# A change to a kernel

A Trainium2 kernel in raw Bass. Each change is traced through the code before it is run; then its result is given, and at the end why.

## The inputs

From the reference program:

~~~python
kernel_name = 'mk_perceiver_d1_seqx_r8_c4ef7a'
~~~

The reference program's inputs, by name, type and shape:

~~~text
x: float32 [32, 64, 128]
ctx_1024: float32 [32, 128, 128]
mask_SxS2_ik0: int32 [64, 128]
L0_xattn_Wq: float32 [128, 128]
L0_xattn_bq: float32 [128]
L0_xattn_Wk: float32 [128, 128]
L0_xattn_bk: float32 [128]
L0_xattn_Wv: float32 [128, 128]
L0_xattn_bv: float32 [128]
L0_xattn_Wo: float32 [128, 128]
L0_xattn_bo: float32 [128]
L0_attn_A: float32 [32]
L0_attn_Wb: float32 [128, 32]
L0_attn_bb: float32 [32]
L0_attn_Wc: float32 [32, 128]
L0_attn_bc: float32 [128]
L0_attn_Wd: float32 [128, 128]
L0_attn_bd: float32 [128]
L0_attn_Wdelta: float32 [128, 32]
L0_attn_bdelta: float32 [32]
L0_ffn_routers: float32 [4, 128, 16]
L0_ffn_W1: float32 [16, 128, 512]
L0_ffn_W2: float32 [16, 512, 128]
~~~

## The kernel

This version passes the check below. Parts that the changes do not touch are left out, as marked.

~~~python
from contextlib import ExitStack
import concourse.bass as bass
from concourse import mybir
P = 128
F32 = mybir.dt.float32
BF16 = mybir.dt.bfloat16
I32 = mybir.dt.int32
ACT = mybir.ActivationFunctionType
ALU = mybir.AluOpType
AX = mybir.AxisListType.X
EPS = 1e-5
MASKED = -1e30
HEADS = 16
def ds(start, size):
    return bass.ds(start, size)
def perceiver_block(nc, x, ctx, mask, Wq, bq, Wk, bk, Wv, bv, Wo, bo, A, Wb, bb, Wc, bc, Wd, bd,
                    Wdelta, bdelta, routers, W1, W2, out):
    B, S, D = x.shape
# ... lines 19 to 21 left out
    L, _, E = routers.shape
    FF = W1.shape[2]
    N = B * S
    NT = N // P
# ... lines 26 to 29 left out
    PIECES = NT + E - 1
    PC = 32
    FC = FF // P
    FIRST = 4
    ADDED = NT - 6
    PARTS = [(0, 4), (4, 7), (7, 10), (10, 13), (13, 16)]
    HALVES = [(0, 8), (8, 16)]
    assert D == P and T == P and S * 2 == P and NG == 4 and E == 16 and L % 2 == 0
# ... lines 38 to 43 stand in the diff
    out_rows = out.rearrange("b s d -> (b s) d")
    out_t = out_rows.rearrange("(t p) d -> p t d", p=P)
    def col(v):
        return v.rearrange("(n a) -> n a", a=1)
    with ExitStack() as stack:
        def sb(name, shape, dt=F32):
            return stack.enter_context(nc.sbuf_tensor(name, shape, dt))
        def sem(name):
            return stack.enter_context(nc.semaphore(name))
        banks = [stack.enter_context(nc.psum_tensor(f"bank{i}", [P, 512], F32)) for i in range(8)]
        wq, wk, wv, wo, wd = (sb(n, [P, D]) for n in ("wq", "wk", "wv", "wo", "wd"))
# ... lines 55 to 61 stand in the diff
        bdl4, bb4, a4 = sb("bdl4", [P, 1]), sb("bb4", [P, 1]), sb("a4", [P, 1])
        a_tmp = sb("a_tmp", [P, 4])
        ident = sb("ident", [P, P])
# ... lines 65 to 76 left out
        iota_j = sb("iota_j", [P, PC])
# ... lines 78 to 80 left out
        sorted_pos = sb("sorted_pos", [P, NT])
# ... lines 82 to 84 left out
        cur = sb("cur", [P, NT, D])
        curT = sb("curT", [P, N])
# ... lines 87 to 97 left out
        bvr2 = sb("bvr2", [P, BT * D])
        vm = sb("vm", [P, 3, BT * 4, 160])
        nmax = sb("nmax", [P, 4, 4])
        pp = sb("pp", [P, 4, 512])
        ppT = sb("ppT", [P, 4, 512])
# ... lines 103 to 106 left out
        ex, eq, nth, rk = (sb(n, [P, 256]) for n in ("ex", "eq", "nth", "rk"))
        ohb = sb("ohb", [P, 256], BF16)
        nmx, mx, sm, place, hop, counts, ends, shift = (
            sb(n, [P, 16]) for n in ("nmx", "mx", "sm", "place", "hop", "counts", "ends", "shift"))
# ... lines 111 to 118 stand in the diff
        vals = sb("vals", [P, NT, 2], BF16)
# ... lines 120 to 128 stand in the diff
        pcmp = sb("pcmp", [1, PC, E - 1])
        pexp, pexp_tile = sb("pexp", [1, PC]), sb("pexp_tile", [1, PC])
        piece_expert = sb("piece_expert", [1, PC], I32)
# ... lines 132 to 147 stand in the diff
        scored = [sem(f"scored{r}") for r in range(4)]
        x2_gathered = [sem(f"x2_gathered{t}") for t in range(NT)]
        gathered = [sem(f"gathered{t}") for t in range(NT)]
# ... lines 151 to 154 left out
        later_weights = [
            (wdl[:], Wdelta), (wb[:], Wb), (wd[:], Wd), (rt[:], routers.rearrange("l d e -> d l e")),
# ... lines 157 to 161 left out
        W_LATER = 16 * len(later_weights)
        assert len(later_weights) <= 3 * (NT - 4)
        def each_tile(body):
            for t in range(NT):
                body(t, t % 2, first=t == 0, last=t == NT - 1)
        def parts(r):
            return HALVES if r == 0 else PARTS
        def nth_part(r, b):
            return b + 1 + (0 if r == 0 else len(HALVES) + (r - 1) * len(PARTS))
        def nth_placed(r, b):
# ... lines 172 to 179 stand in the diff
            return [b for b, (a, z) in enumerate(PARTS) if z - 1 == tile]
        def piece_steps(step):
            for i in range(PIECES + 2):
# ... lines 183 to 187 left out
        def wait_alone(eng, which, value):
            eng.wait_ge(which, value)
            eng.sem_inc(s["waited_alone"], 1)
# ... lines 191 to 194 left out
        def _(sp):
            sp.dma_start(xs[:, 0:FIRST, :], x_t[:, 0:FIRST, :]).then_inc(s["x_first_loaded"], 16)
            def load_ctx(t, u, first, last):
                if t >= 2:
                    wait_alone(sp, s["tr_done"], t - 1)
                sp.dma_start(cx[:, u, :, :], ctx_t[:, ds(t * BT, BT), :]).then_inc(ctx_loaded[u], 16)
            def clear_region(e):
                sp.dma_start(region[e * N:(e + 1) * N, :].rearrange("(p k n) d -> p k (n d)", p=P, k=4),
                             zero_rows[:].unsqueeze(1).broadcast_to([P, 4, 4 * ROW])) \
                    .then_inc(s["region_cleared"], 16)
            load_ctx(0, 0, True, False)
            for dst, src in attention_weights:
                sp.dma_start(dst, src).then_inc(s["w_loaded"], 16)
            load_ctx(1, 1, True, False)
            sp.dma_start(xs[:, FIRST:NT, :], x_t[:, FIRST:NT, :]).then_inc(s["x_loaded"], 16)
            for t in range(2, NT):
# ... lines 211 to 217 stand in the diff
                for dst, src in later_weights[3 * (t - 4):3 * (t - 3)] if t >= 4 else []:
                    sp.dma_start(dst, src).then_inc(s["later_loaded"], 16)
            sp.wait_ge(s["zeros_ready"], 1)
            sp.wait_ge(s["x_updated"], NT)
            for e in range(E - 4):
                clear_region(e)
            sp.wait_ge(s["x2_ready"], 4)
            sp.dma_start(out_t, xs[:]).then_inc(s["x2_stored"], 16)
            sp.wait_ge(s["xT_mm"], NT)
            for e in range(E - 4, E):
                clear_region(e)
            sp.wait_ge(s["x2_stored"], 16)
        @block.gpsimd
        def _(pool):
            g = nc.gpsimd
            g.memset(ident[:], 0.0)
# ... lines 234 to 284 left out
            def tile_of(t):
# ... lines 286 to 291 left out
            def add_out_bias(t):
                pool.wait_ge(s["xln_ready"], t + 1)
                g.tensor_tensor(tile_of(t), tile_of(t), bor[:], ALU.add).then_inc(s["xo_ready"], 1)
# ... lines 295 to 310 left out
            queries(1, 1)
            pool.wait_ge(s["rstd_ready"], 2)
            xln_tile(3, 1)
# ... lines 314 to 325 stand in the diff
            pool.wait_ge(s["ids_ready"], 1)
            def scatter_rows(r):
                for b, (a, z) in enumerate(parts(r)):
                    pool.wait_ge(s["place_ready"], nth_placed(r, b))
                    for t in range(a, z):
                        g.indirect_dma_start(
                            out=region,
                            out_offset=bass.IndirectOffsetOnAxis(ap=place_i[:, t:t + 1], axis=0),
                            in_=yrows[(r + 1) % 2][:, t, :], in_offset=None).then_inc(s["scattered"], 16)
            def gather_rows(layer):
                for t in range(NT):
                    if t == 0 and layer == 0:
                        pool.wait_ge(s["source_ready"], 1)
                        pool.wait_ge(s["rows_stored"], 16)
                    elif t == 0:
                        pool.wait_ge(s["source_ready"], 2 * layer)
                        pool.wait_ge(s["scattered"], layer * 16 * NT)
                    elif t >= 4:
                        if t == 4 and layer > 0:
                            pool.wait_ge(s["source_ready"], 2 * layer + 1)
                        pool.wait_ge(s["xT_mm"], layer * NT + t - 3)
                    g.indirect_dma_start(
                        out=xin[:, t, :], out_offset=None, in_=token_rows if layer == 0 else region,
                        in_offset=bass.IndirectOffsetOnAxis(ap=source_i[:, t:t + 1], axis=0)) \
                        .then_inc(gathered[t], 16)
            def carry_ids(layer):
                for t in range(NT):
# ... lines 353 to 359 stand in the diff
                for t in range(NT):
                    pool.wait_ge(gathered[t], L * 16)
                g.tensor_copy(token_i[:], xin[:, :, ID]).then_inc(s["token_ready"], 1)
                pool.wait_ge(s["token_ready"], 1)
                pool.wait_ge(s["x2_stored"], 16)
                for t in range(ADDED, NT):
                    pool.wait_ge(s["y_ready"], (L - 1) * PIECES + t)
                    g.indirect_dma_start(
                        out=yrows[0][:, t, 0:D], out_offset=None, in_=out_rows,
                        in_offset=bass.IndirectOffsetOnAxis(ap=token_i[:, t:t + 1], axis=0)) \
                        .then_inc(x2_gathered[t], 16)
                for t in range(ADDED):
                    pool.wait_ge(s["out_row"], t + 1)
                    g.indirect_dma_start(
                        out=out_rows, out_offset=bass.IndirectOffsetOnAxis(ap=token_i[:, t:t + 1], axis=0),
                        in_=yrows[0][:, t, 0:D], in_offset=None, compute_op=ALU.add).then_inc(s["out_scattered"], 16)
                for t in range(ADDED, NT):
                    pool.wait_ge(s["out_row"], t + 1)
                    g.indirect_dma_start(
                        out=out_rows, out_offset=bass.IndirectOffsetOnAxis(ap=token_i[:, t:t + 1], axis=0),
                        in_=yrows[0][:, t, 0:D], in_offset=None).then_inc(s["out_scattered"], 16)
                pool.wait_ge(s["out_scattered"], 16 * NT)
            pool.wait_ge(s["oht_ready"], 1)
# ... lines 383 to 386 left out
            for layer in range(L):
                gather_rows(layer)
                if layer + 1 < L:
                    carry_ids(layer)
                    if layer == 0:
                        pool.wait_ge(s["region_cleared"], 16 * E)
# ... lines 393 to 396 left out
        def _(act):
# ... lines 398 to 414 left out
            def evac_qk(t, u):
                act.wait_ge(s["qk_done"], t + 1)
                if t >= 2:
                    act.wait_ge(s["qm_ready"], t - 1)
                    if t >= 4:
                        act.wait_ge(s["x_updated"], t - 3)
# ... lines 421 to 435 left out
            def evac_pt(t, r):
# ... lines 437 to 439 left out
                a.copy(ppT[:, r, :], banks[4][:, :]).then_inc(s["pt_evac_act"], 1)
            def tile(t, u, first, last):
                if not first:
                    evac_pt(t - 1, 2)
                if not last and not first:
                    evac_qk(t + 1, 1 - u)
                if not first:
                    evac_pt(t - 1, 3)
                for r in range(4):
                    exp_scores(t, r, first)
            evac_qk(0, 0)
            evac_qk(1, 1)
            std_of(2, slice(FIRST, NT))
# ... lines 453 to 458 stand in the diff
                    a.copy(curT[:, q * 512:(q + 1) * 512], banks[q][:, :]).then_inc(s["t_evac"], 1)
# ... lines 460 to 465 stand in the diff
            act.wait_ge(s["act_step"], step[0])
            a.activation(a_tmp[:, 1:2], a_tmp[:, 0:1], ACT.Exp, scale=-1.0)
            act.wait_ge(s["scan_mm"], 1)
            a.activation(sC[:], banks[4][:, :], ACT.Abs, bias=bdl4[:, 0:1]).then_inc(s["scan_abs"], 1)
            act.wait_ge(s["scan_abs"], 1)
            a.activation(sC[:], sC[:], ACT.Exp, scale=-1.0).then_inc(s["act_step"], 1)
            step[0] += 1
# ... lines 473 to 487 stand in the diff
                a0, z = parts(r)[b]
                act.wait_ge(s["rmax_ready"], nth_part(r, b))
                if r == 0:
# ... lines 491 to 511 stand in the diff
                def step(i):
                    if i < PIECES:
                        e = entry(piece_expert, i, mybir.EngineType.Activation, E - 1)
                        if i >= 2:
                            act.wait_ge(s["h_mm"], layer * PIECES + (i - 1))
                        a.copy(w1_piece[:, i % 2, :], w1[:, ds(e * FF, FF)]).then_inc(s["w1_staged"], 1)
                    if i < NT:
                        act.wait_ge(s["xT_mm"], layer * NT + (i + 1))
                        a.copy(xT[:, i * P:(i + 1) * P], banks[i % 2][:, 0:P]).then_inc(s["xT_evac"], 1)
                    if 0 <= i - 1 < PIECES:
                        j = i - 1
                        act.wait_ge(s["h_mm"], layer * PIECES + (j + 1))
                        if j >= 2:
# ... lines 525 to 539 stand in the diff
        @block.tensor
        def _(pe):
            mm = nc.tensor.matmul
            pe.wait_ge(s["consts_pool"], 3)
            def transposes_in(t, u):
# ... lines 545 to 548 left out
                elif t >= 2:
                    pe.wait_ge(s["v_evac"], t - 1)
                nc.tensor.transpose(banks[5][:, 0:P], xln[:, u, :], ident[:])
                nc.tensor.transpose(banks[5][:, P:2 * P], cx[:, u, 0, :], ident[:])
                nc.tensor.transpose(banks[5][:, 2 * P:3 * P], cx[:, u, 1, :], ident[:]) \
                    .then_inc(s["tr_done"], 1)
            def project_qk(t, u):
# ... lines 556 to 558 left out
                if t >= 5:
                    pe.wait_ge(s["x_updated"], t - 4)
# ... lines 561 to 628 left out
            def project_out(t, u):
                pe.wait_ge(s["attn_ready"], t + 1)
                if t >= 1:
                    pe.wait_ge(s["x_updated"], t)
# ... lines 633 to 668 left out
            def stay_warm(bank, products):
                for n in range(products):
                    mm(bank[:, :].rearrange("p (k t) -> p k t", k=4), onesb[:],
                       trib[:].unsqueeze(1).broadcast_to([P, 4, P]), start=True, stop=True)
            def transpose_tiles(tiles, wait_for_quarter):
                for q in range(4):
                    wait_for_quarter(q)
                    for k in range(4):
# ... lines 677 to 683 stand in the diff
            for w, bank in ((wdl, banks[4]), (wb, banks[5])):
                for g in range(NG):
                    last = mm(bank[H * g:H * (g + 1), :], w[:], curT[:, g * GW:(g + 1) * GW],
                              start=True, stop=True)
                last.then_inc(s["scan_mm"], 1)
# ... lines 689 to 698 stand in the diff
                last = mm(banks[k // 4][:, (k % 4) * P:(k % 4 + 1) * P], sC[:, c * P:(c + 1) * P],
# ... lines 700 to 706 stand in the diff
                    return banks[5][:, a * E:z * E]
                for k in range(NT):
                    if k % 8 == 0:
                        pe.wait_ge(s["oh_ready"], nth_part(0, k // 8))
                    hot = ohb[:, experts(k, k + 1)]
                    mm(blocks(k + 1, NT + 1).rearrange("p (k e) -> p k e", e=E), onesb[:],
                       hot.unsqueeze(1).broadcast_to([P, NT - k, E]), start=(k == 0), stop=False)
                    last = mm(blocks(k, k + 1), trib[:], hot, start=False, stop=(k == NT - 1))
                last.then_inc(s["rank_mm"], 1)
            def invert():
                pe.wait_ge(s["carried_ready"], 1)
                for k in range(NT):
                    if k % (NT // 2) == 0:
                        pe.wait_ge(s["inv_in"], k // (NT // 2) + 1)
                    last = mm(banks[4][:, 0:2 * NT], ohr[:, k, :],
                              carried[:, k, :, :].rearrange("p v j -> p (v j)"), start=(k == 0), stop=(k == NT - 1))
                last.then_inc(s["inv_done"], 1)
            def ranks(r, b):
                a, z = PARTS[b]
# ... lines 726 to 728 left out
                def count_in(first, hot, start=False, stop=False):
                    return mm(blocks(first, top).rearrange("p (k e) -> p k e", e=E), onesb[:],
                              hot.unsqueeze(1).broadcast_to([P, top - first, E]), start=start, stop=stop)
# ... lines 732 to 734 left out
                for k in range(a):
                    count_in(a, ohb[:, experts(k, k + 1)])
                pe.wait_ge(s["oh_ready"], nth_part(r, b))
                for k in range(a, z):
                    hot = ohb[:, experts(k, k + 1)]
                    if k + 1 < top:
# ... lines 741 to 780 stand in the diff
                        if layer == 0:
                            pe.wait_ge(gathered[i], 16)
                        else:
                            pe.wait_ge(s["scaled"], (layer - 1) * NT + i + 1)
                        if i >= 2:
                            pe.wait_ge(s["xT_evac"], layer * NT + (i - 1))
                        nc.tensor.transpose(banks[i % 2][:, 0:P], xin[:, i, 0:D], ident[:]) \
                            .then_inc(s["xT_mm"], 1)
# ... lines 789 to 794 stand in the diff
                            pe.wait_ge(s["xT_evac"], layer * NT + (j + 1))
                        pe.wait_ge(s["w1_staged"], count(j + 1))
                        if j >= 2:
                            pe.wait_ge(s["h_ready"], count(j - 1))
                        for c in range(FC):
                            last = mm(banks[2 + j % 2][:, c * P:(c + 1) * P],
                                      w1_piece[:, j % 2, c * P:(c + 1) * P], xT[:, ds(tile_of[j] * P, P)],
                                      start=True, stop=True)
                            if c == 1 and i < PIECES:
                                tile_of.append(entry(piece_tile, i, mybir.EngineType.PE, NT - 1))
# ... lines 805 to 832 stand in the diff
                one_layer(layer)
        @block.vector
        def _(dve):
            v = nc.vector
            step = [0]
            def link(ins):
                ins.then_inc(s["dve_step"], 1)
                step[0] += 1
                dve.wait_ge(s["dve_step"], step[0])
            def tile_stats(t):
                return v.bn_stats(st[:, ds(t, 1), :].rearrange("p a k -> p (a k)"),
                                  xs[:, ds(t, 1), :].rearrange("p a d -> p (a d)")).then_inc(s["x_stats"], 1)
            def finish_stats(n, done, tiles):
                dve.wait_ge(s["x_stats"], done)
                m, gap, r = mean[:, tiles], half_gap[:, tiles], rstd[:, tiles]
                v.tensor_tensor(m, st[:, tiles, 1], st[:, tiles, 4], ALU.add)
# ... lines 849 to 853 left out
                v.scalar_tensor_tensor(r, gap, 0.25, r, ALU.mult, ALU.add).then_inc(s["stats_ready"], 1)
# ... lines 855 to 873 left out
            def make_masks():
                dve.wait_ge(s["consts_pool"], 3)
                v.tensor_reduce(out=own_head[:], in_=head_of[:].rearrange("p (g j) -> p j g", j=4), axis=AX,
                                op=ALU.add).then_inc(s["consts_dve"], 1)
# ... lines 878 to 882 left out
                v.tensor_reduce(out=keep_any[:], in_=keep[:], axis=AX, op=ALU.max).then_inc(s["consts_dve"], 1)
# ... lines 884 to 891 left out
            def scores_max(t, r, first):
# ... lines 893 to 895 left out
                v.tensor_reduce(out=nmax[:, r, :], in_=banks[r][:, :].rearrange("p (k t) -> p k t", k=4),
                                axis=AX, op=ALU.max, negate=True).then_inc(s["nmax_ready"], 1)
# ... lines 898 to 903 left out
            def evac_pt(t, r):
# ... lines 905 to 907 left out
                v.tensor_copy(ppT[:, r, :], banks[4 + r][:, :]).then_inc(s["pt_evac_dve"], 1)
# ... lines 909 to 915 left out
            def residual(t, u):
# ... lines 917 to 919 left out
                v.scalar_tensor_tensor(xt, banks[7][:, 3 * P:4 * P], keep_any[:, 0:1], xt, ALU.mult, ALU.add) \
                    .then_inc(s["x_updated"], 1)
                dve.wait_ge(s["x_updated"], t + 1)
# ... lines 923 to 954 left out
            dve.wait_ge(s["later_loaded"], W_LATER)
# ... lines 956 to 960 left out
            for q in (0, 2):
                dve.wait_ge(s["t_done"], q + 1)
                v.tensor_copy(curT[:, q * 512:(q + 1) * 512], banks[q][:, :]).then_inc(s["t_evac"], 1)
# ... lines 964 to 979 left out
            link(v.tensor_tensor_scan(sC[:], not_first[:], sB[:], 0.0, ALU.mult, ALU.add))
# ... lines 981 to 988 left out
            normalise_even_quarters(yrows[1])
            def by_expert(ap):
                return ap.rearrange("p (k e) -> p k e", e=E)
            def over_e(ap, n):
                return ap.unsqueeze(2).broadcast_to([P, n, E])
            def over_k(ap, n):
# ... lines 995 to 1002 stand in the diff
                else:
                    last = v.tensor_tensor(by_expert(ex[:, experts(a, z)]), logits, over_e(nmx[:, a:z], z - a), ALU.add)
                last.then_inc(s["rmax_ready"], 1)
            def choose(r, b):
                a, z = parts(r)[b]
                n, cols = z - a, experts(a, z)
                dve.wait_ge(s["ex_ready"], nth_part(r, b))
                link(v.tensor_reduce(out=mx[:, a:z], in_=by_expert(ex[:, cols]), axis=AX, op=ALU.max))
                link(v.tensor_tensor(by_expert(eq[:, cols]), by_expert(ex[:, cols]), over_e(mx[:, a:z], n),
                                     ALU.is_equal))
                link(v.tensor_tensor_scan(nth[:, cols], not_first16[:, cols], eq[:, cols], 0.0, ALU.mult, ALU.add))
                v.scalar_tensor_tensor(ohb[:, cols], nth[:, cols], 1.0, eq[:, cols], ALU.is_equal, ALU.mult) \
                    .then_inc(s["oh_ready"], 1)
            def weigh(r, b):
                a, z = parts(r)[b]
                link(v.tensor_reduce(out=sm[:, a:z], in_=by_expert(ex[:, experts(a, z)]), axis=AX, op=ALU.add))
# ... lines 1019 to 1021 left out
            def weigh_at_once():
                link(v.tensor_reduce(out=sm[:], in_=by_expert(ex[:]), axis=AX, op=ALU.add))
                link(v.reciprocal(sm[:], sm[:]))
                dve.wait_ge(s["ids_ready"], 1)
                v.scalar_tensor_tensor(yrows[1][:, :, GATE], mx[:], 0.5, sm[:], ALU.mult, ALU.mult) \
                    .then_inc(s["gates_ready"], 1)
            def put(r, b):
                a, z = PARTS[b]
                dve.wait_ge(s["rank_done"], nth_placed(r, b))
                link(v.tensor_tensor(rk[:, experts(a, z)], rank_bank(b)[:, experts(a, z)], ohb[:, experts(a, z)],
                                     ALU.mult))
                link(v.tensor_reduce(out=place[:, a:z], in_=by_expert(rk[:, experts(a, z)]), axis=AX, op=ALU.add))
                v.tensor_copy(place_i[:, a:z], place[:, a:z]).then_inc(s["place_ready"], 1)
            def sources(a, z):
# ... lines 1036 to 1040 left out
                v.tensor_tensor(source_i[:, a:z], hop[:, a:z], sorted_pos[:, a:z], ALU.add) \
                    .then_inc(s["source_ready"], 1)
# ... lines 1043 to 1046 left out
            def find_tokens():
                dve.wait_ge(s["rank_mm"], 1)
                link(v.tensor_tensor_scan(ends[:], ones[:, 0:E], banks[5][:, NT * E:(NT + 1) * E], 0.0,
                                          ALU.mult, ALU.add))
                link(v.tensor_tensor(starts[:], ends[:], banks[5][:, NT * E:(NT + 1) * E], ALU.subtract))
                link(v.tensor_tensor(by_expert(rk[:]), by_expert(banks[5][:, 0:NT * E]), over_k(starts[:], NT),
                                     ALU.add))
                link(v.tensor_tensor(rk[:], rk[:], ohb[:], ALU.mult))
                link(v.tensor_reduce(out=place[:], in_=by_expert(rk[:]), axis=AX, op=ALU.add))
# ... lines 1056 to 1058 left out
                v.tensor_tensor(oht[:], iota_r[:, 0:NT].unsqueeze(1).broadcast_to([P, NT, NT]),
                                tile_i[:].unsqueeze(2).broadcast_to([P, NT, NT]), ALU.is_equal) \
                    .then_inc(s["oht_ready"], 1)
                for half in range(2):
                    a = slice(half * NT // 2, (half + 1) * NT // 2)
# ... lines 1064 to 1070 stand in the diff
                v.tensor_tensor(source_i[:], inv[:, 1, :], token[:], ALU.add).then_inc(s["source_ready"], 1)
            def begin_layer(layer):
                if layer == 0:
                    find_tokens()
                else:
                    link(v.tensor_tensor(counts[:], banks[2][:, NT * E:(NT + 1) * E], region_at[:], ALU.subtract))
                    v.tensor_scalar(shift[:], counts[:], -1.0, float(N), ALU.mult, ALU.add)
                    link(v.tensor_tensor_scan(ends[:], ones[:, 0:E], counts[:], 0.0, ALU.mult, ALU.add))
                    sources(0, 4)
                link(v.tensor_copy(end_i[:], ends[0:1, :]))
                link(v.tensor_scalar(end_i[:], end_i[:], P.bit_length() - 1, None, ALU.logical_shift_right))
                link(v.tensor_tensor(first_piece[:], end_i[:], iota_e1[:], ALU.add))
                link(v.tensor_tensor(pcmp[:], iota_j[0:1, :].unsqueeze(2).broadcast_to([1, PC, E - 1]),
                                     first_piece[:, 0:E - 1].unsqueeze(1).broadcast_to([1, PC, E - 1]),
                                     ALU.is_ge))
                link(v.tensor_reduce(out=pexp[:], in_=pcmp[:], axis=AX, op=ALU.add))
                v.tensor_copy(piece_expert[:], pexp[:])
                link(v.tensor_tensor(pexp_tile[:], iota_j[0:1, :], pexp[:], ALU.subtract))
                v.tensor_scalar(piece_tile[:], pexp_tile[:], float(NT - 1), None, ALU.min) \
# ... lines 1090 to 1100 stand in the diff
                    scale(layer, 1)
            def one_layer(layer):
                routes = layer + 1 < L
                r = layer + 1
                begin_layer(layer)
                def count(j):
                    return layer * PIECES + j
                def finish(t):
                    dve.wait_ge(s["y_ready"], count(t + E))
                    if t >= ADDED:
                        dve.wait_ge(x2_gathered[t], 16)
                        v.scalar_tensor_tensor(yrows[0][:, t, 0:D], yrows[layer % 2][:, t, 0:D],
                                               xin[:, t, GATE:GATE + 1], yrows[0][:, t, 0:D], ALU.mult, ALU.add) \
                            .then_inc(s["out_row"], 1)
                    else:
                        v.tensor_scalar(yrows[0][:, t, 0:D], yrows[layer % 2][:, t, 0:D], xin[:, t, GATE:GATE + 1],
                                        None, ALU.mult).then_inc(s["out_row"], 1)
                def step(i):
                    if layer > 0 and i + 2 < NT:
                        scale(layer, i + 2)
                    if 0 <= i - 1 < PIECES:
                        j = i - 1
                        dve.wait_ge(s["tanh_done"], count(j + 1))
                        if j >= 2:
                            dve.wait_ge(s["y_mm"], count(j - 1))
                        v.scalar_tensor_tensor(hh[:, j % 2, :], th[:, j % 2, :], 1.0, banks[2 + j % 2][:, :],
                                               ALU.add, ALU.mult).then_inc(s["h_ready"], 1)
                    if 0 <= i - 2 < PIECES:
                        j = i - 2
                        tile_of = entry(piece_tile, j, mybir.EngineType.DVE, NT - 1)
# ... lines 1131 to 1153 stand in the diff
            for q in (1, 3):
                dve.wait_ge(s["t_done"], 4 + q + 1)
                v.tensor_copy(curT[:, q * 512:(q + 1) * 512], banks[q][:, :]).then_inc(rowsT_evac[q], 1)
            largest(0, 0)
            largest(0, 1)
# ... lines 1159 to 1161 left out
            for layer in range(L):
# ... lines 1163 to 1183 left out
~~~

## The check

Each version is built for the chip and then run in the instruction-level simulator with its race detector on. The run must end, and the outputs must be finite and agree with the reference within bounds. A version can fail by a data race, a semaphore race, a deadlock, NaN or inf, wrong values, a read of memory that it has not written, or a refusal by the build. The simulator fills memory that was never written with NaN and refuses most reads of bytes that still belong to an earlier tile.

## Change 1, to the kernel above

~~~diff
--- before.py
+++ after.py
@@ -38,6 +38,8 @@
     x_t = x.rearrange("b s d -> (b s) d").rearrange("(t p) d -> p t d", p=P)
     ctx_t = ctx.rearrange("b t d -> t b d")
     ROW = 132
+    LG = E
+    WW = LG + D
     OLD, GATE, ID = D, D + 1, D + 2
     region = nc.dram_tensor("expert_rows", (E * N, ROW), F32, kind="Internal").ap()
     token_rows = nc.dram_tensor("token_rows", (N, ROW), F32, kind="Internal").ap()
@@ -55,7 +57,8 @@
         wdl, wb = sb("wdl", [D, H]), sb("wb", [D, H])
         wc_own = sb("wc_own", [P, NG, D])
         w1 = sb("w1", [P, E * FF])
-        w2 = sb("w2", [P, E * FF])
+        w2 = sb("w2", [P, E * FC * WW])
+        w2_blocks = w2[:].rearrange("p (n w) -> p n w", w=WW)
         rt = sb("rt", [P, L, E])
         bqc, bkc = sb("bqc", [P, 1]), sb("bkc", [P, 1])
         bvr, bor, bcr, bdr = (sb(n, [P, D]) for n in ("bvr", "bor", "bcr", "bdr"))
@@ -111,8 +114,8 @@
         place_i, source_i, token_i = (sb(n, [P, NT], I32) for n in ("place_i", "source_i", "token_i"))
         expert_at, piece_at = (sb(n, [P, NT]) for n in ("expert_at", "piece_at"))
         xin = sb("xin", [P, NT, ROW])
-        yrows = [sb(f"yrows{i}", [P, NT, ROW]) for i in range(2)]
-        yT = sb("yT", [P, 2, P])
+        sums = [sb(f"sums{i}", [P, NT, LG + ROW]) for i in range(2)]
+        yrows = [rows[:, :, LG:LG + ROW] for rows in sums]
         zero_rows = sb("zero_rows", [P, 4 * ROW])
         starts, token = sb("starts", [P, E]), sb("token", [P, NT])
         row_i, tile_i = sb("row_i", [P, NT], I32), sb("tile_i", [P, NT], I32)
@@ -120,9 +123,6 @@
         oht = sb("oht", [P, NT, NT], BF16)
         carried = sb("carried", [P, NT, 2, NT], BF16)
         ohr = sb("ohr", [P, NT, P], BF16)
-        ends_cmp = sb("ends_cmp", [P, NT, E])
-        jump = sb("jump", [P, NT, E])
-        piece_hot = sb("piece_hot", [P, PC, NT])
         wpiece = sb("wpiece", [P, PC])
         end_i = sb("end_i", [1, E], I32)
         first_piece = sb("first_piece", [1, E])
@@ -132,16 +132,22 @@
         piece_tile = sb("piece_tile", [1, PC], I32)
         xT = vm[:].rearrange("p u n x -> p (u n x)")[:, 0:N]
         th, hh, w1_piece = pp[:, 0:2, :], pp[:, 2:4, :], ppT[:, 0:2, :]
+        w2_routed = cur[:].rearrange("p t d -> p (t d)").rearrange("p (n l e) -> p n l e", l=L - 2, e=E)
+        ends_cmp = curT[:, 0:NT * E].rearrange("p (k e) -> p k e", e=E)
+        jump = curT[:, NT * E:2 * NT * E].rearrange("p (k e) -> p k e", e=E)
+        piece_hot = curT[:, 2 * NT * E:4 * NT * E].rearrange("p (j k) -> p j k", k=NT)
+        w2T = [pp[:, 0, :], pp[:, 1, :], pp[:, 2, :], pp[:, 3, :], ppT[:, 2, :], ppT[:, 3, :]]
+        flip_bank = [banks[b] for b in (6, 7, 6, 7, 5, 6, 0, 1, 2, 3, 7, 6, 0, 1, 2, 3)]
         names = """x_first_loaded x_loaded w_loaded later_loaded w1_loaded w2_loaded stored rows_stored
             consts_pool consts_late consts_dve consts_mm dve_step act_step
             stats_ready sqrt_ready offset_ready ln_even ln_odd
             xln_ready tr_done a_evac qk_done v_done qk_evac v_evac qm_ready exp_done
             pt_done pt_evac_dve pt_evac_act od_done attn_ready wo_done x_updated x_stats xb_ready
             t_done t_evac scan_mm scan_abs scan_soft scan_cum scan_b scan_exp scan_h scan_out x2_ready
-            yrow_consts region_cleared y_zeroed ids_ready yT_mm yT_evac logits_done rmax_ready ex_ready oh_ready rank_done
+            yrow_consts region_cleared y_zeroed ids_ready logits_done rmax_ready ex_ready oh_ready rank_done
             place_ready source_ready pieces_ready scaled scattered x2_stored zeros_ready gates_ready rank_mm oht_ready inv_in carried_ready inv_done token_ready out_row out_scattered
             nmax_ready xo_ready rden_ready rstd_ready
-            waited_alone xT_mm xT_evac w1_staged h_mm tanh_done h_ready y_mm y_ready
+            waited_alone w2T_mm w2T_evac slot_mm slot_evac slot_ready xT_mm xT_evac w1_staged h_mm tanh_done h_ready y_mm y_ready
             """.split()
         s = dict(zip(names, [sem(n) for n in names]))
         ctx_loaded = [sem(f"ctx_loaded{u}") for u in range(2)]
@@ -172,8 +178,7 @@
             return b + 1 + (r - 1) * len(PARTS)
         def rank_bank(b):
             return banks[2] if b == len(PARTS) - 1 else banks[5]
-        def logits_bank(r, b):
-            return banks[(4, 6)[b % 2] if r == 0 else (1, 4)[b % 2]]
+        logits_bank = banks[4], banks[7]
         def experts(a, z):
             return slice(a * E, z * E)
         def ending(tile):
@@ -211,7 +216,7 @@
                 load_ctx(t, t % 2, False, False)
                 for e in ([2 * t - 4, 2 * t - 3] if t < 4 else [t]):
                     sp.dma_start(w1[:, e * FF:(e + 1) * FF], W1[e]).then_inc(s["w1_loaded"], 16)
-                    sp.dma_start(w2[:, e * FF:(e + 1) * FF].rearrange("p (c d) -> p c d", c=FC),
+                    sp.dma_start(w2_blocks[:, e * FC:(e + 1) * FC, LG:WW],
                                  W2[e].rearrange("(c p) d -> p c d", p=P)).then_inc(s["w2_loaded"], 16)
                 if t == 4:
                     sp.wait_ge(s["consts_late"], 2)
@@ -314,12 +319,13 @@
             add_out_bias(3)
             pool.wait_ge(s["consts_late"], 2)
             g.memset(zero_rows[:], 0.0).then_inc(s["zeros_ready"], 1)
-            g.memset(yrows[0][:], 0.0).then_inc(s["y_zeroed"], 1)
+            g.memset(sums[0][:], 0.0).then_inc(s["y_zeroed"], 1)
             each_tile(pool_tile)
             wait_normalised(pool, 0, 2)
             wait_normalised(pool, 0, 3)
             g.tensor_tensor(xs[:], xs[:], bcr[:].unsqueeze(1).broadcast_to([P, NT, D]), ALU.add) \
                 .then_inc(s["xb_ready"], 1)
+            g.memset(sums[1][:, :, 0:LG], 0.0)
             g.memset(yrows[1][:, :, D:ROW], 1.0).then_inc(s["yrow_consts"], 1)
             pool.wait_ge(s["yrow_consts"], 1)
             g.tensor_copy(yrows[1][:, :, ID], sorted_pos[:]).then_inc(s["ids_ready"], 1)
@@ -353,7 +359,7 @@
                     pool.wait_ge(gathered[t], (layer + 1) * 16)
                 g.tensor_copy(yrows[layer % 2][:, :, OLD:ID + 1:2], xin[:, :, GATE:ID + 1]) \
                     .then_inc(s["ids_ready"], 1)
-                g.memset(yrows[(layer + 1) % 2][:], 0.0).then_inc(s["y_zeroed"], 1)
+                g.memset(sums[(layer + 1) % 2][:], 0.0).then_inc(s["y_zeroed"], 1)
                 pool.wait_ge(s["ids_ready"], layer + 2)
                 pool.wait_ge(s["y_zeroed"], layer + 2)
             def finish_rows():
@@ -453,6 +459,18 @@
             each_tile(tile)
             evac_pt(NT - 1, 2)
             evac_pt(NT - 1, 3)
+            def evac_flip(e):
+                act.wait_ge(s["w2T_mm"], e + 1)
+                if e >= len(w2T):
+                    act.wait_ge(s["slot_mm"], e - len(w2T) + 1)
+                a.copy(w2T[e % len(w2T)], flip_bank[e][:, :]).then_inc(s["w2T_evac"], 1)
+            def evac_fold(e):
+                act.wait_ge(s["slot_mm"], e + 1)
+                folded = flip_bank[e][:, 0:FC * (L - 1) * E].rearrange("p (c r e) -> p c r e", c=FC, e=E)
+                a.copy(w2_blocks[:, e * FC:(e + 1) * FC, 0:LG], folded[:, :, 0, :])
+                a.copy(w2_routed[:, e * FC:(e + 1) * FC, :, :], folded[:, :, 1:L - 1, :]).then_inc(s["slot_evac"], 1)
+            evac_flip(0)
+            evac_flip(1)
             def evac_tiles():
                 for q in (1, 3):
                     act.wait_ge(s["t_done"], q + 1)
@@ -460,6 +478,8 @@
             std_of(3, slice(0, NT))
             normalise_odd_quarters(0, cur)
             evac_tiles()
+            evac_fold(0)
+            evac_fold(1)
             act.wait_ge(s["later_loaded"], W_LATER)
             a.activation(a_tmp[:, 0:1], a4[:], ACT.Abs).then_inc(s["act_step"], 1)
             step[0] += 1
@@ -473,15 +493,20 @@
             act.wait_ge(s["act_step"], step[0])
             a.activation(sC[:], sC[:], ACT.Ln, bias=1.0)
             a.activation(a_tmp[:, 2:3], a_tmp[:, 1:2], ACT.Ln, bias=1.0).then_inc(s["scan_soft"], 1)
+            evac_flip(2)
+            evac_flip(3)
             act.wait_ge(s["scan_cum"], 1)
             a.activation(decay[:, :, 1:S + 1], sD[:].rearrange("p (b t) -> p b t", t=S), ACT.Exp,
                          scale=-1.0).then_inc(s["scan_exp"], 1)
             act.wait_ge(s["scan_b"], 1)
             a.activation(sA[:], sD[:], ACT.Exp).then_inc(s["scan_exp"], 1)
+            evac_fold(2)
             for q in range(4):
                 act.wait_ge(s["scan_out"], q + 1)
                 a.copy(xs[:, 4 * q:4 * q + 4, :].rearrange("p t d -> p (t d)"), banks[q][:, :]) \
                     .then_inc(s["x2_ready"], 1)
+            evac_flip(4)
+            evac_fold(3)
             std_of(4, slice(0, NT))
             normalise_odd_quarters(1, yrows[1])
             def exponentials(r, b):
@@ -491,21 +516,27 @@
                     last = a.activation(ex[:, experts(a0, z)], ex[:, experts(a0, z)], ACT.Exp)
                 else:
                     for t in range(a0, z):
-                        last = a.activation(ex[:, experts(t, t + 1)], logits_bank(r, b)[:, experts(t, t + 1)],
+                        last = a.activation(ex[:, experts(t, t + 1)], sums[(r + 1) % 2][:, t, 0:LG],
                                             ACT.Exp, bias=nmx[:, t:t + 1], scale=xin[:, t, GATE:GATE + 1])
                 last.then_inc(s["ex_ready"], 1)
             for q in (0, 2):
                 act.wait_ge(s["t_done"], 4 + q + 1)
                 a.copy(curT[:, q * 512:(q + 1) * 512], banks[q][:, :]).then_inc(rowsT_evac[q], 1)
+            evac_fold(4)
+            evac_flip(5)
             for b in range(2):
                 exponentials(0, b)
+            for e in range(6, 10):
+                evac_flip(e)
             act.wait_ge(s["gates_ready"], 1)
-            a.dma_start(token_rows.rearrange("(t p) d -> p t d", p=P), yrows[1][:]).then_inc(s["rows_stored"], 16)
-            def evac_yT(layer, t):
-                act.wait_ge(s["yT_mm"], layer * NT + t + 1)
-                if t >= 2:
-                    act.wait_ge(s["logits_done"], (layer + 1) * NT + t - 1)
-                a.copy(yT[:, t % 2, :], banks[0][:, 0:P]).then_inc(s["yT_evac"], 1)
+            a.dma_start(token_rows.rearrange("(t p) d -> p t d", p=P), yrows[1]).then_inc(s["rows_stored"], 16)
+            evac_fold(5)
+            evac_flip(10)
+            evac_fold(6)
+            evac_fold(7)
+            for e in range(11, E):
+                evac_flip(e)
+                evac_fold(e - 3)
             def one_layer(layer):
                 routes = layer + 1 < L
                 act.wait_ge(s["pieces_ready"], layer + 1)
@@ -525,15 +556,16 @@
                             act.wait_ge(s["h_ready"], layer * PIECES + (j - 1))
                         a.activation(th[:, j % 2, :], banks[2 + j % 2][:, :], ACT.Tanh, scale=0.5) \
                             .then_inc(s["tanh_done"], 1)
-                    if routes and 0 <= i - 18 < NT - 1:
-                        evac_yT(layer, i - 18)
+                    if layer == 0 and i < 3:
+                        evac_fold(E - 3 + i)
                     if routes:
-                        for b in ending(i - 19):
+                        for b in ending(i - 18):
                             exponentials(layer + 1, b)
                 piece_steps(step)
                 if routes:
-                    evac_yT(layer, NT - 1)
                     exponentials(layer + 1, 4)
+                if layer + 2 < L:
+                    a.copy(w2_blocks[:, :, 0:LG], w2_routed[:, :, layer, :]).then_inc(s["slot_ready"], 1)
             act.wait_ge(s["w1_loaded"], 16 * E)
             for layer in range(L):
                 one_layer(layer)
@@ -677,7 +709,27 @@
                         last = nc.tensor.transpose(banks[q][:, k * P:(k + 1) * P], tiles[:, 4 * q + k, 0:D],
                                                    ident[:])
                     last.then_inc(s["t_done"], 1)
-            stay_warm(banks[5], 14)
+            def flip(e):
+                for c in range(FC):
+                    last = nc.tensor.transpose(flip_bank[e][:, c * P:(c + 1) * P],
+                                               w2_blocks[:, e * FC + c, LG:WW], ident[:])
+                last.then_inc(s["w2T_mm"], 1)
+            def fold(e):
+                pe.wait_ge(s["w2T_evac"], e + 1)
+                routers_of_sums = rt[:, 1:L, :].rearrange("p l e -> p (l e)")
+                cols = (L - 1) * E
+                for c in range(FC):
+                    last = mm(flip_bank[e][:, c * cols:(c + 1) * cols], w2T[e % len(w2T)][:, c * P:(c + 1) * P],
+                              routers_of_sums, start=True, stop=True)
+                last.then_inc(s["slot_mm"], 1)
+            pe.wait_ge(s["w2_loaded"], 16 * E)
+            pe.wait_ge(s["later_loaded"], W_LATER)
+            flip(0)
+            pe.wait_ge(s["x_updated"], NT)
+            flip(1)
+            fold(0)
+            fold(1)
+            stay_warm(banks[5], 4)
             transpose_tiles(cur, lambda q: wait_normalised(pe, 0, q))
             pe.wait_ge(s["t_evac"], 4)
             pe.wait_ge(s["later_loaded"], W_LATER)
@@ -689,10 +741,13 @@
             for k in range(NT):
                 mm(banks[k // 4][:, (k % 4) * P:(k % 4 + 1) * P], curT[:, k * P:(k + 1) * P], wd[:],
                    start=(k % 4 == 0), stop=False)
+            pe.wait_ge(s["slot_evac"], 2)
+            flip(2)
+            flip(3)
             pe.wait_ge(s["xb_ready"], 1)
             for k in range(NT):
                 mm(banks[k // 4][:, (k % 4) * P:(k % 4 + 1) * P], ident[:], xs[:, k, :], start=False, stop=False)
-            stay_warm(banks[7], 8)
+            fold(2)
             pe.wait_ge(s["scan_h"], 1)
             for k in range(NT):
                 g, c = k // GT, k % GT
@@ -700,7 +755,12 @@
                           wc_own[:, g, :], start=False, stop=(k % 4 == 3))
                 if k % 4 == 3:
                     last.then_inc(s["scan_out"], 1)
-            stay_warm(banks[7], 24)
+            flip(4)
+            fold(3)
+            pe.wait_ge(s["slot_evac"], 3)
+            flip(5)
+            fold(4)
+            stay_warm(banks[4], 8)
             pe.wait_ge(s["x2_ready"], 4)
             def ranks_at_once():
                 def blocks(a, z):
@@ -741,40 +801,38 @@
                         count_in(k + 1, hot)
                     last = mm(blocks(k, k + 1), trib[:], hot, start=False, stop=(k == z - 1))
                 last.then_inc(s["rank_done"], 1)
-            def logits(r, t, b, rowsT):
-                mm(logits_bank(r, b)[:, experts(t, t + 1)], rowsT, rt[:, r, :], start=True, stop=True) \
-                    .then_inc(s["logits_done"], 1)
+            def logits(t, b):
+                mm(logits_bank[b][:, experts(t, t + 1)], curT[:, t * P:(t + 1) * P], rt[:, 0, :],
+                   start=True, stop=True).then_inc(s["logits_done"], 1)
+            pe.wait_ge(s["slot_evac"], 4)
             transpose_tiles(yrows[1], lambda q: wait_normalised(pe, 1, q))
             for q in range(4):
                 pe.wait_ge(rowsT_evac[q], 1)
                 for t in range(4 * q, 4 * q + 4):
-                    logits(0, t, q // 2, curT[:, t * P:(t + 1) * P])
-            stay_warm(banks[7], 4)
+                    logits(t, q // 2)
+            for e in range(6, 10):
+                flip(e)
+            pe.wait_ge(s["slot_evac"], 5)
             ranks_at_once()
-            stay_warm(banks[7], 16)
+            fold(5)
+            flip(10)
+            fold(6)
+            fold(7)
+            for e in range(11, 14):
+                pe.wait_ge(s["slot_evac"], e - 5)
+                flip(e)
+                fold(e - 3)
             invert()
-            stay_warm(banks[7], 12)
-            pe.wait_ge(s["w2_loaded"], 16 * E)
+            for e in range(14, E):
+                pe.wait_ge(s["slot_evac"], e - 5)
+                flip(e)
+                fold(e - 3)
             def one_layer(layer):
                 routes = layer + 1 < L
                 r = layer + 1
                 pe.wait_ge(s["pieces_ready"], layer + 1)
                 def count(j):
                     return layer * PIECES + j
-                def part_of(t):
-                    return [b for b, (a, z) in enumerate(PARTS) if a <= t < z][0]
-                def transpose_y(t):
-                    pe.wait_ge(s["y_ready"], count(t + E))
-                    if t >= 1:
-                        pe.wait_ge(s["yT_evac"], layer * NT + t)
-                    nc.tensor.transpose(banks[0][:, 0:P], yrows[layer % 2][:, t, 0:D], ident[:]) \
-                        .then_inc(s["yT_mm"], 1)
-                def logits_y(t):
-                    b = part_of(t)
-                    pe.wait_ge(s["yT_evac"], layer * NT + t + 1)
-                    if b >= 2 and t == PARTS[b][0]:
-                        pe.wait_ge(s["ex_ready"], nth_part(r, b - 2))
-                    logits(r, t, b, yT[:, t % 2, :])
                 tile_of = [entry(piece_tile, 0, mybir.EngineType.PE, NT - 1)]
                 def transpose_x(i):
                     if i < NT:
@@ -789,6 +847,8 @@
                 def step(i):
                     if i != 1:
                         transpose_x(i)
+                    if layer == 0 and i == 0:
+                        fold(E - 3)
                     if 0 <= i - 1 < PIECES:
                         j = i - 1
                         if j < NT:
@@ -805,28 +865,28 @@
                         last.then_inc(s["h_mm"], 1)
                     if i == 1:
                         transpose_x(i)
-                    if routes and 0 <= i - 18 < NT - 1:
-                        transpose_y(i - 18)
+                    if layer == 0 and i in (1, 2):
+                        fold(E - 3 + i)
                     if 0 <= i - 2 < PIECES:
                         j = i - 2
                         e = entry(piece_expert, j, mybir.EngineType.PE, E - 1)
                         pe.wait_ge(s["h_ready"], count(j + 1))
                         if j >= 2:
                             pe.wait_ge(s["y_ready"], count(j - 1))
+                        elif layer == 0 and j == 0:
+                            pe.wait_ge(s["slot_evac"], E)
+                        elif routes and j == 0:
+                            pe.wait_ge(s["slot_ready"], layer)
+                        first = 0 if routes else LG
                         for c in range(FC):
-                            last = mm(banks[6 + j % 2][:, 0:D], hh[:, j % 2, c * P:(c + 1) * P],
-                                      w2[:, ds(e * FF + c * P, P)], start=(c == 0), stop=(c == FC - 1))
+                            last = mm(banks[6 + j % 2][:, first:WW], hh[:, j % 2, c * P:(c + 1) * P],
+                                      w2[:, ds((e * FC + c) * WW + first, WW - first)], start=(c == 0), stop=(c == FC - 1))
                         last.then_inc(s["y_mm"], 1)
-                    if routes and 0 <= i - 18 < NT - 1:
-                        logits_y(i - 18)
                     if routes:
-                        for b in ending(i - 20):
+                        for b in ending(i - 19):
                             ranks(r, b)
                 piece_steps(step)
                 if routes:
-                    transpose_y(NT - 1)
-                    stay_warm(banks[7], 2)
-                    logits_y(NT - 1)
                     ranks(r, 4)
                     stay_warm(banks[7], 34)
             for layer in range(L):
@@ -995,8 +1055,12 @@
                 return ap.unsqueeze(1).broadcast_to([P, n, E])
             def largest(r, b):
                 a, z = parts(r)[b]
-                dve.wait_ge(s["logits_done"], r * NT + z)
-                logits = by_expert(logits_bank(r, b)[:, experts(a, z)])
+                if r == 0:
+                    dve.wait_ge(s["logits_done"], z)
+                    logits = by_expert(logits_bank[b][:, experts(a, z)])
+                else:
+                    dve.wait_ge(s["y_ready"], (r - 1) * PIECES + z - 1 + E)
+                    logits = sums[(r + 1) % 2][:, a:z, 0:LG]
                 link(v.tensor_reduce(out=nmx[:, a:z], in_=logits, axis=AX, op=ALU.max, negate=True))
                 if r > 0:
                     last = v.tensor_tensor(nmx[:, a:z], nmx[:, a:z], xin[:, a:z, GATE], ALU.mult)
@@ -1064,7 +1128,7 @@
                     v.tensor_tensor(ohr[:, a, :], iota_r[:].unsqueeze(1).broadcast_to([P, NT // 2, P]),
                                     row_i[:, a].unsqueeze(2).broadcast_to([P, NT // 2, P]), ALU.is_equal) \
                         .then_inc(s["inv_in"], 1)
-                link(v.tensor_tensor(ends_cmp[:], over_e(sorted_pos[:], NT), over_k(ends[:], NT), ALU.is_ge))
+                link(v.tensor_tensor(ends_cmp, over_e(sorted_pos[:], NT), over_k(ends[:], NT), ALU.is_ge))
                 dve.wait_ge(s["inv_done"], 1)
                 inv = banks[4][:, 0:2 * NT].rearrange("p (v j) -> p v j", v=2)
                 link(v.tensor_copy(token[:], inv[:, 0, :]))
@@ -1090,11 +1154,11 @@
                     .then_inc(s["pieces_ready"], 1)
                 if layer > 0:
                     sources(4, NT)
-                link(v.tensor_reduce(out=expert_at[:], in_=ends_cmp[:], axis=AX, op=ALU.add))
+                link(v.tensor_reduce(out=expert_at[:], in_=ends_cmp, axis=AX, op=ALU.add))
                 link(v.tensor_tensor(piece_at[:], expert_at[:], iota_r[:, 0:NT], ALU.add))
-                link(v.tensor_tensor(piece_hot[:], iota_j[:].unsqueeze(2).broadcast_to([P, PC, NT]),
+                link(v.tensor_tensor(piece_hot, iota_j[:].unsqueeze(2).broadcast_to([P, PC, NT]),
                                      piece_at[:].unsqueeze(1).broadcast_to([P, PC, NT]), ALU.is_equal))
-                link(v.tensor_reduce(out=wpiece[:], in_=piece_hot[:], axis=AX, op=ALU.add))
+                link(v.tensor_reduce(out=wpiece[:], in_=piece_hot, axis=AX, op=ALU.add))
                 dve.wait_ge(s["y_zeroed"], layer + 1)
                 if layer > 0:
                     scale(layer, 0)
@@ -1131,23 +1195,22 @@
                         dve.wait_ge(s["y_mm"], count(j + 1))
                         if j >= 1:
                             dve.wait_ge(s["y_ready"], count(j))
-                        sorted_tile = yrows[layer % 2][:, ds(tile_of, 1), 0:D].rearrange("p a d -> p (a d)")
-                        v.scalar_tensor_tensor(sorted_tile, banks[6 + j % 2][:, 0:D], wpiece[:, j:j + 1],
+                        first = 0 if routes else LG
+                        sorted_tile = sums[layer % 2][:, ds(tile_of, 1), first:WW].rearrange("p a d -> p (a d)")
+                        v.scalar_tensor_tensor(sorted_tile, banks[6 + j % 2][:, first:WW], wpiece[:, j:j + 1],
                                                sorted_tile, ALU.mult, ALU.add).then_inc(s["y_ready"], 1)
                     if routes:
+                        for b in ending(i - 17):
+                            largest(r, b)
                         for b in ending(i - 18):
-                            largest(r, b)
-                        for b in ending(i - 19):
                             choose(r, b)
                             weigh(r, b)
-                        for b in ending(i - 21):
+                        for b in ending(i - 20):
                             put(r, b)
                     elif 0 <= i - 17 < NT:
                         finish(i - 17)
                 piece_steps(step)
                 if routes:
-                    put(r, 3)
-                    largest(r, 4)
                     choose(r, 4)
                     weigh(r, 4)
                     put(r, 4)
~~~

### Trace

1. Hunks in order.
 - `LG = E`, `WW = LG + D`: widths 16 and 144.
 - `w2` grows to `E*FC*WW` with view `w2_blocks`.
 - `yrows` become views of `sums`; `yT` goes.
 - `ends_cmp`, `jump`, `piece_hot` move into `curT`; `w2_routed` goes into `cur`; `w2T` is six slots in `pp`/`ppT`; `flip_bank` lists 16 banks.
 - Semaphores `w2T_mm w2T_evac slot_mm slot_evac slot_ready` replace `yT_mm yT_evac`.
 - `logits_bank` is banks 4 and 7. The SP load of `w2` is strided.
 - Pool memsets cover `sums`.
 - ACT gains `evac_flip` and `evac_fold`, and a `w2_blocks` slot copy per layer.
 - PE gains `flip` and `fold`, and loses `transpose_y` and `logits_y`.
 - DVE `largest` reads `sums`, the accumulation is 144 wide, and the routing steps move one earlier.

2. Shapes. `cur` holds 16·128 = 2048 floats per partition. With L = 4, `w2_routed` is n·2·16, so n = 64 = E·FC when FC = 4. A `w1_piece` slot of 512 agrees. `fold` writes 4·48 = 192 columns of one bank, and `flip` writes 512 columns, exactly a bank. The y product writes 144 columns. Each fits.

3. Space. `w2` gains 64·16·4 = 4096 B and `sums` gains 2048 B. Out go `yT` 1024, `ends_cmp` 1024, `jump` 1024 and `piece_hot` 2048. Net growth is 1024 B, and the total cannot be formed from the printed lines.

4. First flips. PE runs `flip(0)` (bank 6), `flip(1)` (bank 7), `fold(0)`, `fold(1)`. `fold(0)` waits `w2T_evac` 1, which ACT's `evac_flip(0)` gives. ACT's `evac_fold(0)` follows `evac_tiles()`, and that waits `t_done` 2 and 4, so all transposes of `cur` are over before `w2_routed` is written there. `flip(2)` into bank 6 waits `slot_evac` 2. Most of what else used banks 6 and 7 before `flip(0)` stands in left-out lines.

5. Middle. `flip(5)` (bank 6) waits `slot_evac` 3, the evacuation of fold 2. Logits into bank 7 wait `slot_evac` 4, the evacuation of fold 3. Do flips 6 to 9 (banks 0 to 3) hit the transposed rows still being read? Every `rowsT_evac[q]` is waited for first. `flip(10)` in bank 7 comes after `ranks_at_once`, whose `oh_ready` waits follow DVE's `largest(0, 1)`. `flip(11)` (bank 6) waits `slot_evac` 6; `flip(12)` (bank 0) waits 7; `flip(13)` (bank 1) waits 8; `flip(14)` (bank 2) waits 9; `flip(15)` (bank 3) waits 10. Each is the evacuation of that bank's previous fold.

6. `w2T` slots. `evac_flip(e)` for e ≥ 6 waits `slot_mm` e − 5, so slot e % 6 has been read by fold e − 6. For e = 15 that is `slot_mm` 10, and PE reaches `fold(9)` before `flip(13)`. No cycle appears on PE or ACT here.

7. Entry to layer 0. PE's last calls before it are `fold(11)` after `flip(14)` and `fold(12)` after `flip(15)`. Fold 12 writes `flip_bank[12]`, bank 0. Next comes `nc.tensor.transpose(banks[i % 2][:, 0:P], ...)` for i = 0, again bank 0. Its waits are `pieces_ready` 1 and `gathered[0]` 16. Does either imply that ACT finished `evac_fold(12)`, i.e. `slot_evac` 13? `pieces_ready` comes from DVE. `gathered[0]` follows Pool waits on `source_ready` and `rows_stored`, and ACT issues the `rows_stored` DMA before even `evac_fold(5)`. The largest `slot_evac` value PE has waited for is 10. Nothing orders the transpose's write of columns 0:128 after ACT's two copies from bank 0, columns 0:192.

8. Layer 0, steps 0 and 1, bank 1. `fold(E - 3)` = `fold(13)` writes `flip_bank[13]`, bank 1, in step 0. In step 1 `transpose_x(1)` writes bank 1. For i = 1 the `xT_evac` wait under `i >= 2` is skipped. The piece-0 product before it waits `xT_evac` 1 and `w1_staged` 1. ACT in its step 0 performs the `w1` copy, then the `xT` copy, and only afterwards `evac_fold(13)`. Both counts therefore precede that read, so this pair too is unordered.

9. Bank 2, step 1. PE writes h of piece 0 into `banks[2 + j % 2]` = bank 2 and increments `h_mm`. Then `if layer == 0 and i in (1, 2): fold(E - 3 + i)` runs `fold(14)`, writing columns 0:192 of `flip_bank[14]`, also bank 2. Its one wait is `w2T_evac` 15, already met because ACT's `evac_flip(14)` lies before the layer. ACT reads bank 2 for Tanh after `h_mm` 1, and DVE reads it again in the `hh` product after `tanh_done` 1. Neither read is ordered against the fold. Bank 3 repeats this with `fold(15)` and piece 1. The Trainium skill's PSUM page says two engines on one bank and quadrant at the same time raise a collision error and that the hardware does not arbitrate.

10. SBUF in the same steps. `fold(14)` reads `w2T[2]` = `pp[:, 2, :]`. `hh` is `pp[:, 2:4, :]`, and DVE writes `hh[:, 0, :]` after `tanh_done` 1 with no `slot_mm` wait. `fold(15)` with `pp[:, 3, :]` is in the same position. By contrast `th` slot 0 is fold 12's and slot 1 is fold 13's, both issued before the product that raises `h_mm` 1, so Tanh is clear of them.

11. Remaining places. `y` matmuls in layer 0 wait `slot_evac` E, covering the slots in `w2`; later routed layers wait `slot_ready`. The ACT slot copy for the next layer follows `exponentials(layer + 1, 4)`, whose `rmax_ready` wait implies DVE's `y_ready` through the last tile's final piece, 15 + E = 31 = PIECES, so all `w2` reads of the layer are over. `ends_cmp` in `curT` is written after `rank_mm`, after the logits read `curT`. Removing the final `largest(r, 4)` is matched: `ending(i - 17)` for tile 15 lands at i = 32, inside PIECES + 2 = 33 trips.

12. Weighing. The middle of the chain is guarded bank by bank, but the last folds share banks 0 to 3 with the layer's own transposes and h products without waits. The earliest pair is `transpose_x(0)` against `evac_fold(12)` in bank 0. Bank 1, then bank 2 with the `hh` slot, follow directly. Wrong h values are also possible, but the unordered accesses exist whatever the timing, so the race detector should report first. Forecast: a data race.

Verdict before the run: it fails with a data race (chance of passing: 6 in 100).

### Result

The version failed with a data race.

~~~text
PsumBankConflict: PSUM bank conflict (core 0): PE WRITE(bank0) and the earlier Activation READ(bank0) both use PSUM bank 0, partitions 0-31, and nothing orders them: the earlier instruction is Activation instruction #402 and engine PE is only synchronized with Activation instructions through #393.
Prior Instruction I-1737 : ACT TensorCopy out=[dt.float32@cur_set+1536:[[2048, 128], [1, 128]]] in=[dt.float32@bank0_set+16:[[512, 128], [48, 4], [1, 32]]]  update:S[slot_evac]++1
Current Instruction I-6119 :  PE Matmult wait:S[gathered0]>=16 out=[dt.float32@bank0_set:[[512, 128], [1, 128]]] in=[dt.float32@ident_set:[[128, 128], [1, 128]], dt.float32@xin_set:[[2112, 128], [1, 128]]] start_tensor_calc=True stop_tensor_calc=True is_transpose=True tile_size=(128, 128) tile_position=(0, 0)  update:S[xT_mm]++1
~~~

## Trying a fix

Step 7 found it: Activation #402 is the `w2_routed` copy of `evac_fold(12)`, and PE's `transpose_x(0)`, waiting on `gathered0`, writes bank0 while synchronized only through #393. Steps 8 to 10 name fold 13 to 15's slips; all need folds and evacuations finished before layer 0.

~~~diff
--- before.py
+++ after.py
@@ -538,4 +538,6 @@
                 evac_flip(e)
                 evac_fold(e - 3)
+            for e in range(E - 3, E):
+                evac_fold(e)
             def one_layer(layer):
                 routes = layer + 1 < L
@@ -557,6 +559,4 @@
                         a.activation(th[:, j % 2, :], banks[2 + j % 2][:, :], ACT.Tanh, scale=0.5) \
                             .then_inc(s["tanh_done"], 1)
-                    if layer == 0 and i < 3:
-                        evac_fold(E - 3 + i)
                     if routes:
                         for b in ending(i - 18):
@@ -828,4 +828,7 @@
                 flip(e)
                 fold(e - 3)
+            for e in range(E - 3, E):
+                fold(e)
+            pe.wait_ge(s["slot_evac"], E)
             def one_layer(layer):
                 routes = layer + 1 < L
@@ -848,6 +851,4 @@
                     if i != 1:
                         transpose_x(i)
-                    if layer == 0 and i == 0:
-                        fold(E - 3)
                     if 0 <= i - 1 < PIECES:
                         j = i - 1
@@ -866,6 +867,4 @@
                     if i == 1:
                         transpose_x(i)
-                    if layer == 0 and i in (1, 2):
-                        fold(E - 3 + i)
                     if 0 <= i - 2 < PIECES:
                         j = i - 2
~~~

PE now issues all sixteen folds, then waits `slot_evac` 16 before any layer-0 write to banks 0 to 3. Folds 14 and 15 also read their `pp` slots before `hh` can replace them. ACT's last three evacuations need only `slot_mm` 14 to 16, which PE gives without waiting on the layer, so no cycle appears. No space is added. A fault hidden in the later routing steps, or a changed expert choice from rounding, remains possible; a pass is likely. Chance of passing: 84 in 100.

The patched version passed the check.

The check reported no unordered access and no wrong value; the patched version was not run on a chip. The patch cures the fault with more order than needed. "all need folds and evacuations finished before layer 0" is too strong: `transpose_x(0)` needs `slot_evac` 13, `transpose_x(1)` 14. The overlap of folds 13 to 15 with layer 0 is given up, and the later `slot_evac` E wait is redundant. No hunk was tested alone.

## Why change 1 failed

The rule comes from the message and the Trainium skill's PSUM page: two engines in one bank × quadrant must be ordered, and hardware does not arbitrate. Before the change, `rowsT_evac[q]` closed the last printed reads of banks 0 to 3 before layer 0. A chip is exposed to a collision or overwritten data if the accesses meet (not run).

The trace in hindsight. The forecast of a data race was right, and step 7 decided it by comparing the highest awaited `slot_evac` with bank 0's own last evacuation. Step 2 took L = 4; the step of 48, the run length of 32 and the offset 1536 in the message bear it out. Step 1 is too broad in two places that do not bear on the fault: the slot copy runs only while `layer + 2 < L`, and in the last layer the accumulation, like the y product of step 2, is 128 wide. Step 4 leaves open the earlier use of banks 6 and 7, most of which stands in left-out lines, and the passing run met no fault there. The message does not name the further faults of steps 8, 9 and 10, but the code supports them. The patched version has none of them: folds 13 to 15 are issued and evacuated before layer 0 writes banks 0 to 3 or `hh`.

To carry over. When a software-pipelined setup chain borrows PSUM banks and scratch, check its last items against the first writes of the phase that follows: each write to a reused bank or slot by another engine must be ordered after its own last user there, by a wait on that user's count or on anything that implies it; a count several items earlier does not. Where setup items run inside the new phase, check also that they do not write a bank, or read a slot, that the phase has already taken.
